# Group size halved from four tiles to two: new step strings, deeper Z rings, a two-slot PSUM ring with lagged vector subtracts, and re-placed layer-0 weights

A Trainium2 kernel in raw Bass, reviewed for correctness before it was run.

## The reference

~~~python
import numpy as np
import jax
import jax.numpy as jnp
def _softmax(x, axis=-1):
    return jax.nn.softmax(x, axis=axis)
def _gelu(x):
    return jax.nn.gelu(x, approximate=True)
def _silu(x):
    return jax.nn.silu(x)
def _sigmoid(x):
    return jax.nn.sigmoid(x)
def _layernorm(x, axis=-1, eps=1e-05):
    m = jnp.mean(x, axis=axis, keepdims=True)
    v = jnp.var(x, axis=axis, keepdims=True)
    return (x - m) / jnp.sqrt(v + eps)
def _scatter_add(tgt, idx, src, axis=0):
    return tgt.at[idx].add(src)
def _segment_sum(src, seg, n):
    return jax.ops.segment_sum(src, seg, n)
kernel_name = 'mk_rec_standalone_d1_rec_r8_55eb64'
def setup_inputs(seed: int=0):
    np.random.seed(seed)
    _w = jnp.asarray
    def _rec_inputs():
        import jax
        import jax.numpy as jnp
        _rk = jax.random.key(seed)
        r_x = -0.000849101 + 1.0004 * jax.random.normal(jax.random.fold_in(_rk, 1), (512, 39, 16), jnp.float32)
        return r_x
    r_x = _rec_inputs()
    def _L0_rec_setup():
        import jax, jax.numpy as jnp
        import numpy as np
        LAYER_SIZES = [128, 128, 128]
        F0 = 39
        D = 16
        B = 256
        key = jax.random.key(seed)
        ks = jax.random.split(key, 4)
        field_nums = [F0, LAYER_SIZES[0] // 2, LAYER_SIZES[1] // 2]
        x = jax.random.normal(ks[0], (B, F0, D), dtype=jnp.float32)
        W0 = jax.random.normal(ks[1], (F0 * field_nums[0], LAYER_SIZES[0]), dtype=jnp.float32) * 0.05
        W1 = jax.random.normal(ks[2], (F0 * field_nums[1], LAYER_SIZES[1]), dtype=jnp.float32) * 0.05
        W2 = jax.random.normal(ks[3], (F0 * field_nums[2], LAYER_SIZES[2]), dtype=jnp.float32) * 0.05
        b0 = jnp.zeros((LAYER_SIZES[0],), jnp.float32)
        b1 = jnp.zeros((LAYER_SIZES[1],), jnp.float32)
        b2 = jnp.zeros((LAYER_SIZES[2],), jnp.float32)
        return {'x': x, 'W0': W0, 'W1': W1, 'W2': W2, 'b0': b0, 'b1': b1, 'b2': b2}
    _L0_rec_all = _L0_rec_setup()
    _L0_rec_in = {k: v for k, v in _L0_rec_all.items() if k in ('W0', 'W1', 'W2', 'b0', 'b1', 'b2')}
    del _L0_rec_all
    return {'r_x': r_x, 'L0_rec_W0': _L0_rec_in['W0'], 'L0_rec_W1': _L0_rec_in['W1'], 'L0_rec_W2': _L0_rec_in['W2'], 'L0_rec_b0': _L0_rec_in['b0'], 'L0_rec_b1': _L0_rec_in['b1'], 'L0_rec_b2': _L0_rec_in['b2']}
def reference(r_x, L0_rec_W0, L0_rec_W1, L0_rec_W2, L0_rec_b0, L0_rec_b1, L0_rec_b2):
    import jax
    import jax.numpy as jnp
    def _L0_rec_ref(x, W0, W1, W2, b0, b1, b2):
        import jax, jax.numpy as jnp
        import numpy as np
        LAYER_SIZES = [128, 128, 128]
        F0 = 39
        D = 16
        B = 256
        Ws = [W0, W1, W2]
        bs = [b0, b1, b2]
        h = x
        outs = []
        n_layers = len(LAYER_SIZES)
        for i, S in enumerate(LAYER_SIZES):
            Fk = h.shape[1]
            Wr = Ws[i].reshape(F0, Fk, S)
            out = jax.nn.relu(jnp.einsum('bfd,bgd,fgs->bsd', x, h, Wr) + bs[i][None, :, None])
            if i != n_layers - 1:
                h, direct = (out[:, :S // 2], out[:, S // 2:])
            else:
                direct = out
            outs.append(direct)
        result = jnp.concatenate(outs, axis=1)
        return jnp.sum(result, axis=-1)
    y = _L0_rec_ref(r_x, L0_rec_W0, L0_rec_W1, L0_rec_W2, L0_rec_b0, L0_rec_b1, L0_rec_b2)
    return y
_drawn_inputs = setup_inputs
def setup_inputs(seed=0):
    import zlib
    import numpy as np
    out = dict(_drawn_inputs(seed))
    spreads = {'L0_rec_b0': (0.0, 0.308), 'L0_rec_b1': (0.0, 0.481), 'L0_rec_b2': (0.0, 0.486)}
    factors = {}
    for name, (base, spread) in spreads.items():
        noise = np.random.default_rng([zlib.crc32(name.encode()), seed]).standard_normal(out[name].shape)
        drawn = base * np.exp(spread * noise) if base else spread * noise
        out[name] = jnp.asarray(drawn.astype(out[name].dtype))
    for name, factor in factors.items():
        out[name] = (out[name] * factor).astype(out[name].dtype)
    return out
~~~

## The kernel before

This version passed the check below.

~~~python
from contextlib import ExitStack
import concourse.bass as bass
from concourse import mybir
F32 = mybir.dt.float32
F32R = mybir.dt.float32r
ALU = mybir.AluOpType
ACT = mybir.ActivationFunctionType
AX_X = mybir.AxisListType.X
FIELDS = 39
DIM = 16
BATCH = 512
SIZE = 128
HALF = SIZE // 2
COLS = BATCH * DIM
N = 512
BLOCKS = COLS // N
PAIRS = BLOCKS // 2
BB = N // DIM
SHIFTS = FIELDS // 2 + 1
PER = 3
T0 = -(-SHIFTS // PER)
P0 = PER * FIELDS
P0_LAST = (SHIFTS - PER * (T0 - 1)) * FIELDS
T12 = -(-FIELDS // 2)
G = 4
TILES = (T0, T12, T12)
KINDS = ("PW", "PVPWP", "WVPVP")
STEP = [(l, g, KINDS[l][g]) for l in (1, 0, 2) for g in range(len(KINDS[l]))]
FIRST_STEP = [e for e in STEP if e[0] == 0]
LAST_STEP = [e for e in STEP if e[0] != 0]
WHOLE_RING, RAW_RING, HI_RING, LO_RING = 2, 2, 3, 2
TWICE = 2
SUMS_AT = (2, 1)
RELU2_AT = (1, 3)
RELU0_AT = (2, 2)
def tiles_of(layer, g):
    return range(G * g, min(G * g + G, TILES[layer]))
def rows_of(layer, t):
    if layer == 0:
        return P0 if t < T0 - 1 else P0_LAST
    return 128 if t < T12 - 1 else HALF
def weight_places():
    place, n = {}, {"split": 0, "whole": 0}
    for layer, g, kind in STEP:
        for t in tiles_of(layer, g):
            if kind != "W":
                place[layer, t] = n["split"]
                n["split"] += 1
            elif layer:
                place[layer, t] = n["whole"]
                n["whole"] += 1
            else:
                place[layer, t] = t
    return place, n["split"], n["whole"]
PLACE, N_SPLIT, N_WHOLE = weight_places()
def cin(nc, x2, w0a, w0b, w1, w2, b, out):
    w_dram = [None, w1, w2]
    with ExitStack() as ctx:
        def sb(name, shape, dt=F32):
            return ctx.enter_context(nc.sbuf_tensor(name, shape, dt))
        def psum(name, shape):
            return ctx.enter_context(nc.psum_tensor(name, shape, F32))
        def sem(name):
            return ctx.enter_context(nc.semaphore(name))
        w0 = sb("w0", [P0, T0, SIZE])
        w_whole = sb("w_whole", [128, N_WHOLE, SIZE])
        w_hi = sb("w_hi", [128, N_SPLIT, SIZE], F32R)
        w_lo = sb("w_lo", [128, N_SPLIT, SIZE], F32R)
        bias = sb("bias", [128, 3])
        xrep = sb("xrep", [P0, N])
        xshift = sb("xshift", [P0, T0, N])
        G12 = len(KINDS[1])
        xwide2 = sb("xwide2", [128, 2, G * TWICE, N])
        xwide1 = sb("xwide1", [128, T12 - G * TWICE, N])
        z_whole = sb("z_whole", [128, WHOLE_RING, G, N])
        z_raw = sb("z_raw", [128, RAW_RING, G, N])
        z_hi = sb("z_hi", [128, HI_RING, G, N], F32R)
        z_lo = sb("z_lo", [128, LO_RING, G, N], F32R)
        direct = sb("direct", [128, 2, N])
        last = sb("last", [128, N])
        sums01 = sb("sums01", [128, BATCH])
        sums2 = sb("sums2", [128, BATCH])
        acc = psum("acc", [128, 2, N])
        h = [psum("h0", [128, N]), psum("h1", [128, N])]
        z_psum = psum("z_psum", [128, G, N])
        stage = [None, xwide2[:, 1, 0:G, :].rearrange("p a (b s) -> p (a b) s", s=SIZE),
                 xwide2[:, 1, G:2 * G, :].rearrange("p a (b s) -> p (a b) s", s=SIZE)]
        w0t = direct[:].rearrange("p a (b s) -> p (a b) s", s=SIZE)[0:P0, 0:T0, :]
        w0_in = sem("w0_in")
        w0_folded = sem("w0_folded")
        w_staged = [None, sem("w1_staged"), sem("w2_staged")]
        w_whole_in = sem("w_whole_in")
        w_hi_made = sem("w_hi_made")
        w_lo_made = sem("w_lo_made")
        bias_in = sem("bias_in")
        xs_in = sem("xs_in")
        xw2_in = [[sem(f"xw_in{p}_{g}") for g in range(TWICE)] for p in range(2)]
        xw1_in = {g: sem(f"xw_in_{g}") for g in range(TWICE, G12)}
        made = {k: sem(f"z_made_{k}") for k in "WPV"}
        hi_made = sem("hi_made")
        lo_made = {"P": sem("lo_made_P"), "V": sem("lo_made_V")}
        whole_used = sem("whole_used")
        split_used = sem("split_used")
        h_ready = [sem("h0_ready"), sem("h1_ready")]
        acc_read = [sem(f"acc_read{l}") for l in range(3)]
        summed = sem("summed")
        out_sent = sem("out_sent")
        def order(j):
            if isinstance(j, int) and j in (-1, BLOCKS - 1):
                return FIRST_STEP if j < 0 else LAST_STEP
            return STEP
        def before(kinds, j, pos):
            here = sum(e[2] in kinds for e in order(j)[:pos])
            if isinstance(j, int) and j < 0:
                return here
            return sum(e[2] in kinds for e in FIRST_STEP) + j * sum(e[2] in kinds for e in STEP) + here
        def slot(kinds, pair, par, pos, ring):
            j = 2 * pair + par
            return before(kinds, j if isinstance(j, int) else par, pos) % ring
        for kinds, ring in (("W", WHOLE_RING), ("P", RAW_RING), ("PV", HI_RING), ("PV", LO_RING)):
            assert 2 * sum(e[2] in kinds for e in STEP) % ring == 0
        def place_of(j, layer, g):
            return [e[:2] for e in order(j)].index((layer, g))
        def acc_of(layer, pair, par):
            return acc[:, par if layer == 0 else 1 - par, :]
        def ready(eng, semaphore, value, needed=0):
            if not isinstance(value, int) or value > 0:
                eng.wait_ge(semaphore, value)
        block = ctx.enter_context(nc.Block())
        @block.sync
        def _(sp):
            def load_shifted(j):
                for a in range(PER):
                    rows = slice(a * FIELDS, (a + 1) * FIELDS)
                    sp.dma_start(xrep[rows, :], x2[0:FIELDS, bass.ds(N * j, N)]).then_inc(xs_in, 16)
                    src = bass.AP(x2.tensor, x2.offset + COLS * a + N * j,
                                  [[COLS, FIELDS], [PER * COLS, T0], [1, N]])
                    sp.dma_start(xshift[rows, :, :], src).then_inc(xs_in, 16)
            def load_wide(dst, landed, j, g):
                for e in range(2):
                    src = bass.AP(x2.tensor, x2.offset + COLS * (2 * G * g + e) + N * j,
                                  [[0, HALF], [2 * COLS, G], [1, N]])
                    sp.dma_start(dst[HALF * e:HALF * (e + 1), :, :], src).then_inc(landed, 16)
            def load_twice(j, par, g):
                load_wide(xwide2[:, par, G * g:G * (g + 1), :], xw2_in[par][g], j, g)
            def load_once(j, g):
                load_wide(xwide1[:, G * (g - TWICE):G * (g + 1 - TWICE), :], xw1_in[g], j, g)
            def refill(pair, par, far=True):
                j = 2 * pair + par
                if far:
                    pos = place_of(j, 0, len(KINDS[0]) - 1)
                    kind = order(j)[pos][2]
                    sp.wait_ge(made[kind], before(kind, j, pos) + 1)
                    load_shifted(j + 2)
                for g in range(G12):
                    if g < TWICE and not far:
                        continue
                    pos = place_of(j, 2, g)
                    kind = order(j)[pos][2]
                    sp.wait_ge(made[kind], before(kind, j, pos) + 1)
                    if g < TWICE:
                        load_twice(j + 2, par, g)
                    else:
                        load_once(j + 1, g)
            sp.dma_start(w0[:], w0a).then_inc(w0_in, 16)
            sp.dma_start(w0t, w0b).then_inc(w0_in, 16)
            load_shifted(0)
            sp.dma_start(bias[:], b).then_inc(bias_in, 16)
            for layer in (1, 2):
                for g in range(G12):
                    ts = tiles_of(layer, g)
                    at = PLACE[layer, ts[0]]
                    src = w_dram[layer][:, ts[0]:ts[-1] + 1, :]
                    if KINDS[layer][g] == "W":
                        sp.dma_start(w_whole[:, at:at + len(ts), :], src).then_inc(w_whole_in, 16)
                    else:
                        at -= SPLIT_FROM[layer]
                        sp.dma_start(stage[layer][:, at:at + len(ts), :], src).then_inc(w_staged[layer], 16)
                if layer == 1:
                    for g in range(TWICE):
                        load_twice(0, 0, g)
                    for g in range(TWICE, G12):
                        load_once(0, g)
            ready(sp, made[KINDS[0][-1]], before(KINDS[0][-1], -1, len(KINDS[0])))
            load_shifted(1)
            sp.wait_ge(w_lo_made, 3)
            for g in range(TWICE):
                load_twice(1, 1, g)
            with sp.Fori(0, PAIRS - 1) as pair:
                for par in range(2):
                    refill(pair, par)
            refill(PAIRS - 1, 0, far=False)
            sp.wait_ge(summed, 2 * BLOCKS)
            sp.dma_start(out[0:HALF, :], sums01[HALF:SIZE, :]).then_inc(out_sent, 16)
            sp.dma_start(out[HALF:SIZE, :], sums01[0:HALF, :]).then_inc(out_sent, 16)
            sp.dma_start(out[SIZE:2 * SIZE, :], sums2[:, :]).then_inc(out_sent, 16)
            sp.wait_ge(out_sent, 48)
        @block.vector
        def _(dve):
            def products(pair, par, pos):
                j = 2 * pair + par
                layer, g, kind = order(j)[pos]
                n = len(tiles_of(layer, g))
                rows = P0 if layer == 0 else 128
                if layer == 0:
                    if g == 0:
                        dve.wait_ge(xs_in, 32 * PER * (j + 2))
                    in0 = xrep[:, None, :].to_broadcast([P0, n, N])
                    in1 = xshift[:, G * g:G * g + n, :]
                else:
                    if g == 0:
                        dve.wait_ge(h_ready[layer - 1], 2 * (j + 1))
                    in0 = h[layer - 1][:, None, :].to_broadcast([128, n, N])
                    if g < TWICE:
                        in1 = xwide2[:, par, G * g:G * g + n, :]
                        if layer == 1:
                            dve.wait_ge(xw2_in[par][g], 32 * (pair + 1))
                    else:
                        in1 = xwide1[:, G * (g - TWICE):G * (g - TWICE) + n, :]
                        if layer == 1:
                            dve.wait_ge(xw1_in[g], 32 * (j + 1))
                number = before(kind, j, pos)
                if kind == "W":
                    ready(dve, whole_used, number - WHOLE_RING + 1)
                    dst = z_whole[0:rows, slot("W", pair, par, pos, WHOLE_RING), 0:n, :]
                elif kind == "P":
                    ready(dve, lo_made["P"], number - RAW_RING + 1)
                    dst = z_raw[0:rows, slot("P", pair, par, pos, RAW_RING), 0:n, :]
                else:
                    ready(dve, lo_made["V"], number)
                    dst = z_psum[0:rows, 0:n, :]
                nc.vector.tensor_tensor(dst, in0, in1, ALU.mult).then_inc(made[kind], 1)
            def subtract(pair, par, pos):
                j = 2 * pair + par
                layer, g, _ = order(j)[pos]
                n = len(tiles_of(layer, g))
                rows = P0 if layer == 0 else 128
                number = before("PV", j, pos)
                dve.wait_ge(hi_made, number + 1)
                ready(dve, split_used, number - LO_RING + 1)
                nc.vector.tensor_tensor(z_lo[0:rows, slot("PV", pair, par, pos, LO_RING), 0:n, :],
                                        z_psum[0:rows, 0:n, :],
                                        z_hi[0:rows, slot("PV", pair, par, pos, HI_RING), 0:n, :].bitcast(F32),
                                        ALU.subtract).then_inc(lo_made["V"], 1)
            def sum_direct(j, par):
                dve.wait_ge(acc_read[1], j + 1)
                nc.vector.tensor_reduce(sums01[:, bass.ds(BB * j, BB)],
                                        direct[:, par, :].rearrange("p (b d) -> p b d", d=DIM),
                                        AX_X, ALU.add).then_inc(summed, 1)
            def sum_last(j):
                dve.wait_ge(acc_read[2], j + 1)
                nc.vector.tensor_reduce(sums2[:, bass.ds(BB * j, BB)],
                                        last[:].rearrange("p (b d) -> p b d", d=DIM),
                                        AX_X, ALU.add).then_inc(summed, 1)
            def step(pair, par):
                j = 2 * pair + par
                late = None
                for pos, (layer, g, kind) in enumerate(order(j)):
                    products(pair, par, pos)
                    if late is not None:
                        subtract(pair, par, late)
                    late = pos if kind == "V" else None
                    if (layer, g) == SUMS_AT:
                        sum_direct(j, par)
                        if not isinstance(j, int) or j > 0:
                            sum_last(j - 1)
                if late is not None:
                    subtract(pair, par, late)
            dve.wait_ge(w0_in, 32)
            nc.vector.tensor_tensor(w0[:], w0[:], w0t, ALU.add).then_inc(w0_folded, 1)
            for pos in range(len(FIRST_STEP)):
                products(-1, 1, pos)
            step(0, 0)
            step(0, 1)
            with dve.Fori(1, PAIRS - 1) as pair:
                for par in range(2):
                    step(pair, par)
            step(PAIRS - 1, 0)
            step(PAIRS - 1, 1)
            sum_last(BLOCKS - 1)
        @block.gpsimd
        def _(pool):
            def subtract(pair, par, pos):
                j = 2 * pair + par
                layer, g, _ = order(j)[pos]
                n = len(tiles_of(layer, g))
                rows = P0 if layer == 0 else 128
                number = before("PV", j, pos)
                pool.wait_ge(hi_made, number + 1)
                ready(pool, split_used, number - LO_RING + 1)
                nc.gpsimd.tensor_tensor(z_lo[0:rows, slot("PV", pair, par, pos, LO_RING), 0:n, :],
                                        z_raw[0:rows, slot("P", pair, par, pos, RAW_RING), 0:n, :],
                                        z_hi[0:rows, slot("PV", pair, par, pos, HI_RING), 0:n, :].bitcast(F32),
                                        ALU.subtract).then_inc(lo_made["P"], 1)
            def step(pair, par):
                for pos, (_, _, kind) in enumerate(order(2 * pair + par)):
                    if kind == "P":
                        subtract(pair, par, pos)
            def split(layer, raw, a, n, rows):
                pool.wait_ge(w_hi_made, layer + 1)
                nc.gpsimd.tensor_tensor(w_lo[0:rows, a:a + n, :], raw, w_hi[0:rows, a:a + n, :].bitcast(F32),
                                        ALU.subtract).then_inc(w_lo_made, 1)
            for layer in range(3):
                n = SPLIT_COUNT[layer]
                if layer == 0:
                    split(0, w0[:, 0:n, :], SPLIT_FROM[0], n, P0)
                    step(-1, 1)
                else:
                    split(layer, stage[layer][:, 0:n, :], SPLIT_FROM[layer], n, 128)
            step(0, 0)
            step(0, 1)
            with pool.Fori(1, PAIRS - 1) as pair:
                for par in range(2):
                    step(pair, par)
            step(PAIRS - 1, 0)
            step(PAIRS - 1, 1)
        @block.tensor
        def _(pe):
            def contract(pair, par, pos):
                j = 2 * pair + par
                layer, g, kind = order(j)[pos]
                ts = tiles_of(layer, g)
                last_g = g == len(KINDS[layer]) - 1
                dst = acc_of(layer, pair, par)
                number = before(kind, j, pos)
                def matmul(w, z, t, first, final):
                    rows = rows_of(layer, t)
                    return nc.tensor.matmul(dst, w[0:rows, PLACE[layer, t], :], z[0:rows, t - G * g, :],
                                            start=first and g == 0 and t == ts[0],
                                            stop=final and last_g and t == ts[-1])
                if g == 0 and layer == 1:
                    pe.wait_ge(acc_read[0], j + 1)
                elif g == 0 and layer == 2:
                    pe.wait_ge(acc_read[1], j + 1)
                elif g == 0:
                    ready(pe, acc_read[2], j)
                if kind == "W":
                    pe.wait_ge(made["W"], number + 1)
                    z = z_whole[:, slot("W", pair, par, pos, WHOLE_RING)]
                    for t in ts:
                        mm = matmul(w0 if layer == 0 else w_whole, z, t, True, True)
                    mm.then_inc(whole_used, 1)
                    return
                pe.wait_ge(hi_made, before("PV", j, pos) + 1)
                hi = z_hi[:, slot("PV", pair, par, pos, HI_RING)]
                for t in ts:
                    matmul(w_hi, hi, t, True, False)
                for t in ts:
                    matmul(w_lo, hi, t, False, False)
                pe.wait_ge(lo_made[kind], number + 1)
                lo = z_lo[:, slot("PV", pair, par, pos, LO_RING)]
                for t in ts:
                    mm = matmul(w_hi, lo, t, False, True)
                mm.then_inc(split_used, 1)
            def step(pair, par):
                for pos in range(len(order(2 * pair + par))):
                    contract(pair, par, pos)
            pe.wait_ge(w0_folded, 1)
            pe.wait_ge(w_lo_made, 1)
            step(-1, 1)
            pe.wait_ge(w_whole_in, 16 * sum(k == "W" for k in KINDS[1] + KINDS[2]))
            pe.wait_ge(w_lo_made, 3)
            step(0, 0)
            step(0, 1)
            with pe.Fori(1, PAIRS - 1) as pair:
                for par in range(2):
                    step(pair, par)
            step(PAIRS - 1, 0)
            step(PAIRS - 1, 1)
        @block.scalar
        def _(act):
            def high_part(pair, par, pos):
                j = 2 * pair + par
                layer, g, kind = order(j)[pos]
                n = len(tiles_of(layer, g))
                rows = P0 if layer == 0 else 128
                act.wait_ge(made[kind], before(kind, j, pos) + 1)
                ready(act, split_used, before("PV", j, pos) - HI_RING + 1)
                if kind == "P":
                    src = z_raw[0:rows, slot("P", pair, par, pos, RAW_RING), 0:n, :]
                else:
                    src = z_psum[0:rows, 0:n, :]
                nc.scalar.copy(z_hi[0:rows, slot("PV", pair, par, pos, HI_RING), 0:n, :], src).then_inc(hi_made, 1)
            def relu(dst, src, layer, rows):
                return nc.scalar.activation(dst, src, ACT.Relu, bias=bias[rows, layer:layer + 1])
            def wait_acc(layer, j, step_j):
                pos = place_of(step_j, layer, len(KINDS[layer]) - 1)
                if KINDS[layer][-1] == "W":
                    act.wait_ge(whole_used, before("W", step_j, pos) + 1)
                else:
                    act.wait_ge(split_used, before("PV", step_j, pos) + 1)
            def relu0(pair, par):
                j = 2 * pair + par
                wait_acc(0, j + 1, j)
                a = acc_of(0, pair, par)
                relu(h[0][0:HALF, :], a[0:HALF, :], 0, slice(0, HALF)).then_inc(h_ready[0], 1)
                relu(h[0][HALF:, :], a[0:HALF, :], 0, slice(0, HALF)).then_inc(h_ready[0], 1)
                relu(direct[HALF:, 1 - par, :], a[HALF:, :], 0, slice(HALF, SIZE)).then_inc(acc_read[0], 1)
            def relu1(pair, par):
                j = 2 * pair + par
                wait_acc(1, j, j)
                a = acc_of(1, pair, par)
                relu(h[1][0:HALF, :], a[HALF:, :], 1, slice(HALF, SIZE)).then_inc(h_ready[1], 1)
                relu(h[1][HALF:, :], a[HALF:, :], 1, slice(HALF, SIZE)).then_inc(h_ready[1], 1)
                relu(direct[0:HALF, par, :], a[0:HALF, :], 1, slice(0, HALF)).then_inc(acc_read[1], 1)
            def relu2(pair, par):
                j = 2 * pair + par
                wait_acc(2, j, j)
                relu(last[:], acc_of(2, pair, par), 2, slice(0, SIZE)).then_inc(acc_read[2], 1)
            def step(pair, par):
                j = 2 * pair + par
                for pos, (layer, g, kind) in enumerate(order(j)):
                    if (layer, g) == RELU2_AT and not (isinstance(j, int) and j == 0):
                        relu2(pair + par - 1, 1 - par)
                    if (layer, g) == (2, 0):
                        relu1(pair, par)
                    if (layer, g) == RELU0_AT and not (isinstance(j, int) and j == BLOCKS - 1):
                        relu0(pair, par)
                    if kind != "W":
                        high_part(pair, par, pos)
            def split(layer, raw, a, n, rows):
                nc.scalar.copy(w_hi[0:rows, a:a + n, :], raw).then_inc(w_hi_made, 1)
            act.wait_ge(w0_folded, 1)
            split(0, w0[:, 0:SPLIT_COUNT[0], :], SPLIT_FROM[0], SPLIT_COUNT[0], P0)
            for pos, (_, _, kind) in enumerate(FIRST_STEP):
                if kind != "W":
                    high_part(-1, 1, pos)
            for layer in (1, 2):
                act.wait_ge(w_staged[layer], 16 * sum(k != "W" for k in KINDS[layer]))
                split(layer, stage[layer][:, 0:SPLIT_COUNT[layer], :], SPLIT_FROM[layer],
                      SPLIT_COUNT[layer], 128)
            act.wait_ge(bias_in, 16)
            relu0(-1, 1)
            step(0, 0)
            step(0, 1)
            with act.Fori(1, PAIRS - 1) as pair:
                for par in range(2):
                    step(pair, par)
            step(PAIRS - 1, 0)
            step(PAIRS - 1, 1)
            relu2(PAIRS - 1, 1)
SPLIT_FROM = [min([PLACE[l, t] for _l, g, k in STEP if _l == l and k != "W" for t in tiles_of(l, g)]) for l in range(3)]
SPLIT_COUNT = [sum(len(tiles_of(l, g)) for _l, g, k in STEP if _l == l and k != "W") for l in range(3)]
def kernel(r_x, L0_rec_W0, L0_rec_W1, L0_rec_W2, L0_rec_b0, L0_rec_b1, L0_rec_b2):
    import numpy as np
    import concourse.bacc as bacc
    from concourse.bass_utils import run_bass_kernel_spmd
    x = np.asarray(r_x).transpose(1, 0, 2).reshape(FIELDS, COLS)
    w0 = np.asarray(L0_rec_W0).reshape(FIELDS, FIELDS, SIZE)
    w0a = np.zeros((PER, FIELDS, T0, SIZE), np.float32)
    w0b = np.zeros((PER, FIELDS, T0, SIZE), np.float32)
    f = np.arange(FIELDS)
    for s in range(SHIFTS):
        g = (f + s) % FIELDS
        w0a[s % PER, :, s // PER] = w0[f, g]
        if s:
            w0b[s % PER, :, s // PER] = w0[g, f]
    def tiled(w):
        rows = np.zeros((T12 * 128, SIZE), np.float32)
        rows[:w.shape[0]] = w
        return rows.reshape(T12, 128, SIZE).transpose(1, 0, 2)
    def swapped(w):
        return np.concatenate([w[..., HALF:], w[..., :HALF]], axis=-1)
    arrays = {
        "x2": np.concatenate([x, x]),
        "w0a": w0a.reshape(P0, T0, SIZE),
        "w0b": w0b.reshape(P0, T0, SIZE),
        "w1": tiled(swapped(np.asarray(L0_rec_W1))),
        "w2": tiled(np.asarray(L0_rec_W2)),
        "b": np.stack([np.asarray(L0_rec_b0), swapped(np.asarray(L0_rec_b1)), np.asarray(L0_rec_b2)], axis=1),
    }
    arrays = {k: np.ascontiguousarray(v) for k, v in arrays.items()}
    nc = bacc.Bacc("TRN2", target_bir_lowering=False, num_devices=1)
    args = [nc.dram_tensor(k, v.shape, F32, kind="ExternalInput").ap() for k, v in arrays.items()]
    out = nc.dram_tensor("out", (2 * SIZE, BATCH), F32, kind="ExternalOutput").ap()
    cin(nc, *args, out)
    r = run_bass_kernel_spmd(nc, [arrays], core_ids=[0])
    return np.ascontiguousarray(r.results[0]["out"].T)
~~~

## The change

The change cuts the unit of work from four contraction tiles to two, so that products, high parts, low parts and matmuls pass between engines at a finer grain. Ring depths double so that the same on-chip bytes hold twice as many groups in flight. `z_psum` becomes a ring of two slots, and the vector engine's low-part subtract trails its product by `V_LAG` positions instead of one. Layer 0 alternates split and whole groups ("PWPW"), so all seven of its weight tiles are now split and stored at their own tile index.

~~~diff
--- before.py
+++ after.py
@@ -21,37 +21,38 @@
 T0 = -(-SHIFTS // PER)
 P0 = PER * FIELDS
 P0_LAST = (SHIFTS - PER * (T0 - 1)) * FIELDS
 T12 = -(-FIELDS // 2)
-G = 4
+G = 2
 TILES = (T0, T12, T12)
-KINDS = ("PW", "PVPWP", "WVPVP")
+KINDS = ("PWPW", "PVPWPPVPWP", "WPVPPPWPVP")
 STEP = [(l, g, KINDS[l][g]) for l in (1, 0, 2) for g in range(len(KINDS[l]))]
 FIRST_STEP = [e for e in STEP if e[0] == 0]
 LAST_STEP = [e for e in STEP if e[0] != 0]
-WHOLE_RING, RAW_RING, HI_RING, LO_RING = 2, 2, 3, 2
-TWICE = 2
-SUMS_AT = (2, 1)
-RELU2_AT = (1, 3)
-RELU0_AT = (2, 2)
+WHOLE_RING, RAW_RING, PSUM_RING, HI_RING, LO_RING = 4, 4, 2, 6, 4
+TWICE = 4
+SUMS_AT = (2, 2)
+V_LAG = 2
+RELU2_AT = (1, 4)
+RELU0_AT = (2, 4)
 def tiles_of(layer, g):
     return range(G * g, min(G * g + G, TILES[layer]))
 def rows_of(layer, t):
     if layer == 0:
         return P0 if t < T0 - 1 else P0_LAST
     return 128 if t < T12 - 1 else HALF
 def weight_places():
-    place, n = {}, {"split": 0, "whole": 0}
+    place, n = {}, {"split": T0, "whole": 0}
     for layer, g, kind in STEP:
         for t in tiles_of(layer, g):
-            if kind != "W":
+            if layer == 0:
+                place[layer, t] = t
+            elif kind != "W":
                 place[layer, t] = n["split"]
                 n["split"] += 1
-            elif layer:
+            else:
                 place[layer, t] = n["whole"]
                 n["whole"] += 1
-            else:
-                place[layer, t] = t
     return place, n["split"], n["whole"]
 PLACE, N_SPLIT, N_WHOLE = weight_places()
 def cin(nc, x2, w0a, w0b, w1, w2, b, out):
     w_dram = [None, w1, w2]
@@ -81,11 +82,11 @@
         sums01 = sb("sums01", [128, BATCH])
         sums2 = sb("sums2", [128, BATCH])
         acc = psum("acc", [128, 2, N])
         h = [psum("h0", [128, N]), psum("h1", [128, N])]
-        z_psum = psum("z_psum", [128, G, N])
-        stage = [None, xwide2[:, 1, 0:G, :].rearrange("p a (b s) -> p (a b) s", s=SIZE),
-                 xwide2[:, 1, G:2 * G, :].rearrange("p a (b s) -> p (a b) s", s=SIZE)]
+        z_psum = psum("z_psum", [128, PSUM_RING, G, N])
+        stage = [None, xwide2[:, 1, 0:4, :].rearrange("p a (b s) -> p (a b) s", s=SIZE),
+                 xwide2[:, 1, 4:8, :].rearrange("p a (b s) -> p (a b) s", s=SIZE)]
         w0t = direct[:].rearrange("p a (b s) -> p (a b) s", s=SIZE)[0:P0, 0:T0, :]
         w0_in = sem("w0_in")
         w0_folded = sem("w0_folded")
         w_staged = [None, sem("w1_staged"), sem("w2_staged")]
@@ -116,9 +117,9 @@
             return sum(e[2] in kinds for e in FIRST_STEP) + j * sum(e[2] in kinds for e in STEP) + here
         def slot(kinds, pair, par, pos, ring):
             j = 2 * pair + par
             return before(kinds, j if isinstance(j, int) else par, pos) % ring
-        for kinds, ring in (("W", WHOLE_RING), ("P", RAW_RING), ("PV", HI_RING), ("PV", LO_RING)):
+        for kinds, ring in (("W", WHOLE_RING), ("P", RAW_RING), ("V", PSUM_RING), ("PV", HI_RING), ("PV", LO_RING)):
             assert 2 * sum(e[2] in kinds for e in STEP) % ring == 0
         def place_of(j, layer, g):
             return [e[:2] for e in order(j)].index((layer, g))
         def acc_of(layer, pair, par):
@@ -226,10 +227,10 @@
                 elif kind == "P":
                     ready(dve, lo_made["P"], number - RAW_RING + 1)
                     dst = z_raw[0:rows, slot("P", pair, par, pos, RAW_RING), 0:n, :]
                 else:
-                    ready(dve, lo_made["V"], number)
-                    dst = z_psum[0:rows, 0:n, :]
+                    ready(dve, lo_made["V"], number - PSUM_RING + 1)
+                    dst = z_psum[0:rows, slot("V", pair, par, pos, PSUM_RING), 0:n, :]
                 nc.vector.tensor_tensor(dst, in0, in1, ALU.mult).then_inc(made[kind], 1)
             def subtract(pair, par, pos):
                 j = 2 * pair + par
                 layer, g, _ = order(j)[pos]
@@ -238,9 +239,9 @@
                 number = before("PV", j, pos)
                 dve.wait_ge(hi_made, number + 1)
                 ready(dve, split_used, number - LO_RING + 1)
                 nc.vector.tensor_tensor(z_lo[0:rows, slot("PV", pair, par, pos, LO_RING), 0:n, :],
-                                        z_psum[0:rows, 0:n, :],
+                                        z_psum[0:rows, slot("V", pair, par, pos, PSUM_RING), 0:n, :],
                                         z_hi[0:rows, slot("PV", pair, par, pos, HI_RING), 0:n, :].bitcast(F32),
                                         ALU.subtract).then_inc(lo_made["V"], 1)
             def sum_direct(j, par):
                 dve.wait_ge(acc_read[1], j + 1)
@@ -253,20 +254,21 @@
                                         last[:].rearrange("p (b d) -> p b d", d=DIM),
                                         AX_X, ALU.add).then_inc(summed, 1)
             def step(pair, par):
                 j = 2 * pair + par
-                late = None
+                late = []
                 for pos, (layer, g, kind) in enumerate(order(j)):
                     products(pair, par, pos)
-                    if late is not None:
-                        subtract(pair, par, late)
-                    late = pos if kind == "V" else None
+                    while late and pos >= late[0] + V_LAG:
+                        subtract(pair, par, late.pop(0))
+                    if kind == "V":
+                        late.append(pos)
                     if (layer, g) == SUMS_AT:
                         sum_direct(j, par)
                         if not isinstance(j, int) or j > 0:
                             sum_last(j - 1)
-                if late is not None:
-                    subtract(pair, par, late)
+                for p in late:
+                    subtract(pair, par, p)
             dve.wait_ge(w0_in, 32)
             nc.vector.tensor_tensor(w0[:], w0[:], w0t, ALU.add).then_inc(w0_folded, 1)
             for pos in range(len(FIRST_STEP)):
                 products(-1, 1, pos)
@@ -378,9 +380,9 @@
                 ready(act, split_used, before("PV", j, pos) - HI_RING + 1)
                 if kind == "P":
                     src = z_raw[0:rows, slot("P", pair, par, pos, RAW_RING), 0:n, :]
                 else:
-                    src = z_psum[0:rows, 0:n, :]
+                    src = z_psum[0:rows, slot("V", pair, par, pos, PSUM_RING), 0:n, :]
                 nc.scalar.copy(z_hi[0:rows, slot("PV", pair, par, pos, HI_RING), 0:n, :], src).then_inc(hi_made, 1)
             def relu(dst, src, layer, rows):
                 return nc.scalar.activation(dst, src, ACT.Relu, bias=bias[rows, layer:layer + 1])
             def wait_acc(layer, j, step_j):
@@ -439,9 +441,9 @@
             step(PAIRS - 1, 0)
             step(PAIRS - 1, 1)
             relu2(PAIRS - 1, 1)
 SPLIT_FROM = [min([PLACE[l, t] for _l, g, k in STEP if _l == l and k != "W" for t in tiles_of(l, g)]) for l in range(3)]
-SPLIT_COUNT = [sum(len(tiles_of(l, g)) for _l, g, k in STEP if _l == l and k != "W") for l in range(3)]
+SPLIT_COUNT = [T0] + [sum(len(tiles_of(l, g)) for _l, g, k in STEP if _l == l and k != "W") for l in (1, 2)]
 def kernel(r_x, L0_rec_W0, L0_rec_W1, L0_rec_W2, L0_rec_b0, L0_rec_b1, L0_rec_b2):
     import numpy as np
     import concourse.bacc as bacc
     from concourse.bass_utils import run_bass_kernel_spmd
~~~

## The check

The check is the build for the chip, then a run in the instruction-level simulator with its race detector on. The run must end, and the outputs must be finite and agree with the reference within bounds. The ways it can end:

A. it passes
B. a data race: two accesses to the same memory (SBUF, PSUM or DRAM) that nothing orders, a PSUM bank conflict among them
C. a semaphore race: a wait that different increments can meet, or an increment or clear that is not ordered with a wait and can change what the wait sees
D. deadlock or hang: instructions wait on each other for ever, whether the build finds the cycle, the simulator stops, or the run times out
E. NaN or inf turns up in an output or on the way
F. wrong values: finite, but they differ from the reference by more than the check allows
G. a read of memory that was never written or still holds another tile's data, or an access out of bounds
H. the build refuses the kernel: no space, an operand or instruction that the hardware rules do not allow, or a check of the builder such as low-precision accumulation
I. the chip stops the program with an error

## The review, before the run

**Counts.** The `KINDS` strings have 4, 10 and 10 letters, matching 7, 20 and 20 tiles at `G = 2`. One step has P=14, V=4, W=6 and PV=18; the first step has P=2 and W=2. The ring assertion needs 12%4, 28%4, 8%2, 36%6 and 36%4 to be 0, and all are. Slots computed from `par` inside a loop therefore agree with those from an integer `j`.

**Weights.** Split places start at `T0`: layer 0 has 0–6, layer 1 has 7–22 and layer 2 has 23–38. `SPLIT_FROM` is 0, 7, 23 and `SPLIT_COUNT` is 7, 16, 16. Each stage view holds 4·4 = 16 tiles, so it fits exactly. Eight staged DMAs per layer meet a wait of 128, and four whole-weight DMAs meet 64. Layer-0 P tiles 0, 1, 4 and 5 read `w_hi`/`w_lo`, filled on 117 rows. W tiles 2, 3 and 6 read `w0` at index t.

**Space.** SBUF comes to about 205,300 bytes per partition, against 202,300 before. The Trainium skill's "SBUF — State Buffer" page gives about 208 KiB usable. PSUM is 2+1+1+4 = 8 banks. A `z_psum` slot is 4 KiB, two whole banks, so ACT reading one slot and DVE writing the other never share a bank.

**Ring reuse.**
- `z_psum`: `ready(dve, lo_made["V"], number - PSUM_RING + 1)` waits for the subtract of V number−2, which itself waited for ACT through `hi_made`. Safe.
- `z_raw`: `lo_made["P"]` ≥ number−3 covers the Pool read, and the ACT read before it. Safe.
- `z_hi` and `z_lo`: `split_used` ≥ number−5 and number−3, with one PE increment per PV group in order. Safe.
- `z_whole`: `whole_used` ≥ number−3. Safe.

**Deadlock through the lag (least trusted).** V sits at positions 1, 6, 16 and 22 of a step. Subtracts come after products 3, 8 and 18, and at the step's end.
- Products between a V and its subtract wait only on a P or W four back, which precedes that V, and in layer 1 also on SP's loads, which do not need that V. Product 18, for example, waits for the P at position 10.
- DVE blocks on `h_ready[1]` at position 14 and on `h_ready[0]` at the next position 0. Its `late` list is empty at both.
- `sum_direct` and `sum_last` run at position 16 with one V pending. They wait for relu1(j) and relu2(j−1), neither of which needs that V.
- relu2 stands before position 4 on ACT, and the high part for V at 1 is already issued. relu0 stands before position 18, with the high part for V at 16 issued.
- relu1 needs PE through position 9; both layer-1 subtracts are done by product 8.
- An ACT high part at PV index r needs PE index r−6. Layer-0 index 9 needs index 3, so no high part waits for a relu behind it.
- In the last step V sits at 1, 6, 12 and 18, with layer 2 starting at 10. The same reasoning holds.

**Accumulators.** The bank choice and the `acc_read` waits are unchanged. Layer 0 still ends in W and relu0 waits on `whole_used`; layers 1 and 2 end in P and wait on `split_used`. Start is set once per layer, at g 0 and its first tile, W or P.

**`direct`, `last`, `h`.** Each ACT rewrite follows a high part that waited for a DVE product issued after the old reads. This survives moving `SUMS_AT`, `RELU2_AT` and `RELU0_AT`.

**Loads.** `TWICE = 4` keeps eight tiles in `xwide2`, and 20−8 = 12 fit `xwide1` exactly. SP first waits for `made["W"]` ≥ 2, the true last product of the first step. `summed` reaches 16+16 = 32.

**Shapes and numerics.** Layer-0 group 3 has n = 1, and all three operands are [117, 1, 512]. Each layer keeps its number of split and whole tiles, so precision is unchanged.

**Remaining risk.** The loop bodies carry about twice as many register-valued waits and more dynamic DMA offsets; a build limit there cannot be excluded by reading.

A 86%, B 3%, C 1%, D 4%, E 0%, F 2%, G 1%, H 3%, I 0%.

Forecast: A.

## The result

The version passed the check.

## Which parts matter

Each of these was run through the same check:

- the change without its part at lines 85 to 120 (from `z_psum = psum("z_psum", [128, G, N])`) of the kernel before: was refused by the build ("IndexError: slice (Some(8), Some(10), None) for dimension 1 is out of range [0, 8] for [128, 8, 128] /   line 478, in kernel: cin(nc, *args, out) /   line 131, in cin: @block.sync")
- the change without its part at lines 230 to 242 (from `ready(dve, lo_made["V"], number)`) of the kernel before: was refused by the build ("AssertionError: tensor_tensor free size mismatch: AP[0] has 2048 elements per partition, AP[1] has 1024 elements per partition /   line 199, in cin: @block.vector /   line 275, in _: step(0, 0)")
- the change without its part at lines 382 to 443 (from `src = z_psum[0:rows, 0:n, :]`) of the kernel before: was refused by the build ("AssertionError: tensor_copy free size mismatch: AP[0] has 1024 elements per partition, AP[1] has 2048 elements per partition /   line 372, in cin: @block.scalar /   line 436, in _: step(0, 0)")

## Why

**The lag on the vector engine.** A subtract now trails its product by `V_LAG = 2`, so it could stand behind a wait that needs it. In a full step V sits at positions 1, 6, 16 and 22. `while late and pos >= late[0] + V_LAG:` places the subtracts after products 3, 8 and 18, and the closing `for p in late:` flushes the fourth.

DVE waits on `h_ready[1]` at position 14 and on `h_ready[0]` at the next step's position 0. At both, `late` is empty. The wait inside `sum_direct` at position 16 is for relu1 of the same block, hence PE through position 9; the one inside `sum_last` is for relu2 of the block before. The pending V at 16 is not part of either.

The margin is thinnest in the last block, where layer 2 starts at position 10. A lag of 4 would put the subtract of V at 6 after product 10. Product 10 first waits on `h_ready[1]`, so on relu1. Relu1 waits for PE through position 9, and PE would stand at position 6 on `lo_made["V"]`, which reaches the awaited count only with that later subtract. That would hang (not run).

**The `z_psum` ring.** A slot is 2 × 512 fp32, which is two banks, so two slots never share a bank; with `acc` and `h` all eight banks are used. DVE writes a slot, ACT reads it after `made["V"]`, and the subtract reads it after `hi_made`. The next write to it waits with `ready(dve, lo_made["V"], number - PSUM_RING + 1)`, that is, for the subtract of V number−2.

All three users had to take the new dimension. With the old DVE lines, or with the old ACT line, `0:n` falls on the ring dimension and covers both slots. The build refused both: 2048 elements against 1024 for `tensor_tensor`, and 1024 against 2048 for the copy.

**The staging views.** These were written with `G`, but they hold 16 tiles of weights. Left as `xwide2[:, 1, 0:G, :]` with `G = 2`, a view has 2 × 4 = 8 tiles. The build refused slice 8 to 10 of `[128, 8, 128]`. The new bounds `0:4` and `4:8` restore 16.

**Layer-0 weights.** The split groups now hold tiles 0, 1, 4 and 5, no longer a run from tile 0. `place[layer, t] = t` and `SPLIT_COUNT = [T0] + ...` split all seven tiles in place. With the old count of 4, places 4 and 5 of `w_hi` and `w_lo` would never be written, and PE would read them. That is not run on its own: the trial without lines 382 to 443 also dropped this line, and stopped at the ACT copy first.

**Other rings.** `z_raw`, `z_whole` and `z_lo` wait for the group four back, and `z_hi` for the one six back. Two steps hold 28 P, 12 W, 8 V and 36 split groups. Each count divides by its ring, so a slot computed from `par` inside a loop is the right one.

**Not settled.** No run varies the ring depths, `V_LAG`, `TWICE`, the relu and sum positions or the weight places alone. The pass shows that together they hold; the reasons come from counting.

## On a chip

The reuse of `direct`, `last` and `h` takes a later DVE product's increment as proof that earlier DVE reads have ended; this rests on the code and on the strict-FIFO queues that the Trainium skill's "PSUM — Partial Sum Buffer" page states for VectorE. Nothing shown gives the accuracy of the float32r hi/lo products on a chip, or whether the smaller groups run faster there.

## The review in hindsight

The forecast was right. The deciding step was the trace of the lag: subtracts after products 3, 8 and 18 and at the step's end, set against the DVE waits at positions 14 and 0, with "Its `late` list is empty at both."

The review also counted the staging views ("4·4 = 16 tiles, so it fits exactly"). That is the place where one of the partial versions was refused.

One step was thin. The last block was closed with "The same reasoning holds", although layer 2 starts there at position 10, so a subtract after product 8 has the least room. The positions it listed were correct, and working them through gives the same result.

## What to carry to other kernels

When a group-size constant changes, look for views sized with that constant that hold something else: the staging views here hold 16 weight tiles at either group size, and left in terms of `G` they were refused by the build. When a buffer gains a ring dimension, index it at every writer and reader, because an old slice then falls on the new dimension; here the build caught it because the element counts differed. When a consumer is moved later in an engine's own program, list each wait that engine meets in between and check that none depends on the postponed instruction, including in a shortened last step.
